# A change to a kernel

A Trainium2 kernel in Tile for eight cores. Each change is traced through the code before it is run; then its result is given, and at the end why.

## The inputs

From the reference program:

~~~python
kernel_name = 'mk_adaln_d1_jaxref_r2_a8e631'
~~~

The reference program's inputs, by name, type and shape, before any split over the cores:

~~~text
L0_attn_x: bfloat16 [2, 4096, 512]
L0_attn_time_maa_x: bfloat16 [512]
L0_attn_time_maa_wkvrg: bfloat16 [5, 512]
L0_attn_tm_w1: bfloat16 [512, 160]
L0_attn_tm_w2: bfloat16 [5, 32, 512]
L0_attn_time_decay: bfloat16 [512]
L0_attn_td_w1: bfloat16 [512, 64]
L0_attn_td_w2: bfloat16 [64, 512]
L0_attn_time_faaaa: bfloat16 [16, 32]
L0_attn_Wr: bfloat16 [512, 512]
L0_attn_Wk: bfloat16 [512, 512]
L0_attn_Wv: bfloat16 [512, 512]
L0_attn_Wg: bfloat16 [512, 512]
L0_attn_Wo: bfloat16 [512, 512]
L0_attn_ln_w: bfloat16 [512]
L0_attn_ln_b: bfloat16 [512]
L0_ffn_w_gate: bfloat16 [1408, 512]
L0_ffn_w_up: bfloat16 [1408, 512]
L0_ffn_w_down: bfloat16 [512, 1408]
L0_c: bfloat16 [2, 512]
L0_wmod: bfloat16 [512, 3072]
~~~

## The kernel

This version passes the check below.

~~~python
import contextlib
import numpy as np
import ml_dtypes
import concourse.bass as bass
from concourse import mybir
A = mybir.AluOpType
F = mybir.ActivationFunctionType
X = mybir.AxisListType.X
BF = mybir.dt.bfloat16
F16 = mybir.dt.float16
F32 = mybir.dt.float32
U16 = mybir.dt.uint16
I32 = mybir.dt.int32
LV = (16, 8, 4, 2)
def input_shard_spec():
    all8 = ("core_a", "core_b", "hbm")
    return {
        "L0_c": ("core_a", None),
        "L0_ffn_w_gate": (all8, None),
        "L0_ffn_w_up": (all8, None),
        "L0_ffn_w_down": (all8, None),
    }
def _decay_sums():
    m = np.zeros((128, 6, 128), np.float32)
    for c in range(4):
        for p in range(32):
            col = c * 32 + p
            for li, l in enumerate(LV):
                mid = (p // (2 * l)) * 2 * l + l
                lo, hi = (p + 1, mid) if p < mid else (mid, p)
                m[c * 32 + lo:c * 32 + hi, li, col] = 1
            m[c * 32:c * 32 + p, 4, col] = 1
            m[c * 32 + p + 1:c * 32 + 32, 5, col] = 1
    d = np.zeros((128, 4), np.float32)
    for c in range(4):
        d[c * 32:c * 32 + 32, c] = 1
    return np.concatenate([m.reshape(128, 768), d], axis=1).astype(ml_dtypes.bfloat16)
def _masks():
    s = np.arange(32)[:, None]
    t = np.arange(32)[None, :]
    ms = []
    for l in LV:
        ms.append(((s // (2 * l)) == (t // (2 * l))) & (s % (2 * l) < l) & (t % (2 * l) >= l))
    return np.tile(np.stack(ms, 1).astype(np.uint16), (4, 1, 1)).copy()
def _near_mask():
    s = np.arange(32)[:, None]
    t = np.arange(32)[None, :]
    m = (s == t) | ((t % 2 == 1) & (s == t - 1))
    return np.tile(m.astype(np.float32), (4, 1)).astype(ml_dtypes.bfloat16)
def _head_ones():
    m = np.zeros((128, 4), np.float32)
    for i in range(4):
        m[32 * i:32 * i + 32, i] = 1
    return m.astype(ml_dtypes.bfloat16)
def _core_table():
    t = np.zeros((8, 16), np.float32)
    for r in range(8):
        for j in range(3):
            t[r, j] = 1.0 if j < r % 4 else 0.0
        t[r, 8] = 0.0 if r % 4 == 0 else 1.0
        t[r, 9 + r // 4] = 1.0
    return t
def kernel(tc, ins, outs):
    nc = tc.nc
    V, S, G, T = nc.vector, nc.scalar, nc.gpsimd, nc.tensor
    g = lambda n: ins["L0_" + n]
    xf = g("attn_x")[:, :, :].rearrange("b t c -> (b t) c")
    outf = outs[0][:, :, :].rearrange("b t c -> (b t) c")
    t_sum = nc.inline_tensor(_decay_sums())
    t_mask = nc.inline_tensor(_masks())
    t_raw = nc.inline_tensor(_near_mask())
    t_ones = nc.inline_tensor(_head_ones())
    t_core = nc.inline_tensor(_core_table())
    t_id = nc.inline_tensor(np.eye(128).astype(ml_dtypes.bfloat16))
    pid = nc.sync.partition_id()
    def bc(ap, shape, axis):
        return ap.unsqueeze(axis).broadcast_to(shape)
    with tc.sbuf_pool(name="keep", bufs=1) as kp, contextlib.ExitStack() as stk:
        ident = kp.tile([128, 128], BF, name="ident")
        identh = kp.tile([128, 128], F16, name="identh")
        rows = kp.tile([40, 128], BF, name="rows")
        def rowload(i, ap, n):
            nc.scalar.dma_start(out=rows[i:i + n, :], in_=ap)
        rowload(0, g("c")[:, :].rearrange("o (k p) -> (o k) p", p=128), 4)
        nc.scalar.dma_start(out=ident[:], in_=t_id[:, :])
        rowload(4, g("attn_time_maa_x")[:].rearrange("(k p) -> k p", p=128), 4)
        rowload(8, g("attn_time_maa_wkvrg")[:, :].rearrange("f (k p) -> (f k) p", p=128), 20)
        rowload(28, g("attn_time_faaaa")[:, :].rearrange("(a b) c -> a (b c)", a=4), 4)
        rowload(32, g("attn_ln_w")[:].rearrange("(k p) -> k p", p=128), 4)
        rowload(36, g("attn_ln_b")[:].rearrange("(k p) -> k p", p=128), 4)
        xts = [kp.tile([128, 2, 512], BF, name=f"xt{q}") for q in range(4)]
        halo = kp.tile([1, 512], BF, name="halo")
        core = kp.tile([128, 16], F32, name="core")
        def xload(q):
            nc.sync.dma_start(out=xts[q][:],
                              in_=xf[bass.ds(pid * 1024 + q * 256, 256), :].rearrange("(g p) c -> p g c", p=128))
        V.tensor_copy(identh[:], ident[:])
        cb1 = kp.tile([128, 512], BF, name="cb1")
        sbb = kp.tile([128, 512], BF, name="sbb")
        gbb = kp.tile([128, 512], BF, name="gbb")
        wo = kp.tile([128, 4, 512], BF, name="wo")
        vec = kp.tile([128, 40], F32, name="vec")
        mhalf = kp.tile([128, 16], F32, name="mhalf")
        G.memset(mhalf[:], -0.5)
        rhat = kp.tile([128, 4, 1024], BF, name="rhat")
        vt = kp.tile([128, 8, 512], BF, name="vt")
        act = kp.tile([128, 8, 512], BF, name="act")
        g2 = kp.tile([128, 4, 1024], BF, name="g2")
        zst = [kp.tile([128, 4, 32, 9], F32, name=f"zst{q}") for q in range(4)]
        V.memset(zst[0][:, :, :, 0], 0.0)
        dch = kp.tile([128, 4, 32], F32, name="dch")
        cum = kp.tile([128, 4, 33], F32, name="cum")
        V.memset(cum[:, :, 0:1], 1.0)
        zer = kp.tile([128, 8], F32, name="zer")
        V.memset(zer[:], 0.0)
        fin = kp.tile([128, 132], F32, name="fin")
        fall = kp.tile([128, 8, 132], F32, name="fall")
        wsend = kp.tile([128, 2112], BF, name="wsend")
        lw = [kp.tile([128, 2, 512], BF, name=f"lw{q}") for q in range(4)]
        kT = [kp.tile([128, 4, 256], BF, name=f"kT{q}") for q in range(4)]
        rT = [kp.tile([128, 4, 256], BF, name=f"rT{q}") for q in range(4)]
        sums = kp.tile([128, 772], BF, name="sums")
        masks = kp.tile([128, 4, 32], U16, name="masks")
        nearm = kp.tile([128, 32], BF, name="nearm")
        ones = kp.tile([128, 4], BF, name="ones")
        onu = kp.tile([128, 4, 4], BF, name="onu")
        def quant(pool, src, P, nb, dst, eng_mul, tg=""):
            am = pool.tile([P, nb], F32, name="q_am" + tg)
            V.tensor_reduce(am[:], src, X, A.max, apply_absolute_value=True)
            sc = pool.tile([P, nb], F32, name="q_sc" + tg)
            V.tensor_scalar(sc[:], am[:], 16384.0 / 6.0, 16384.0 * 1e-12, A.mult, A.max)
            rs = pool.tile([P, nb], F32, name="q_rs" + tg)
            V.reciprocal(rs[:], sc[:])
            y = pool.tile([P, nb, 16], F16, name="q_y" + tg)
            eng_mul.tensor_tensor(y[:], src, bc(rs[:], [P, nb, 16], 2), A.mult)
            yf = y[:].rearrange("p a b -> p (a b)").bitcast(U16)
            V.tensor_scalar(yf, yf, 255.0, None, A.add)
            V.tensor_scalar(yf, yf, 0xFE00, None, A.bitwise_and)
            eng_mul.tensor_tensor(dst, y[:], bc(sc[:], [P, nb, 16], 2), A.mult)
        with tc.sbuf_pool(name="w1", bufs=1, reuse_waits="tile") as w1, \
                tc.psum_pool(name="pb", bufs=1, reuse_waits="tile") as pb, \
                tc.sbuf_pool(name="t2", bufs=2, reuse_waits="tile") as t2:
            def bank(shape=(128, 512), dt=F32, tg="x"):
                return pb.tile(list(shape), dt, name="b" + tg, tag="b" + tg, bufs={"x": 1, "m": 2, "p": 2, "z": 1, "e": 2}[tg])
            def wload(name, eng=nc.sync):
                t = w1.tile([128, 4, 512], BF, name="w_" + name)
                eng.dma_start(out=t[:], in_=g("attn_" + name)[:, :].rearrange("(k p) n -> p k n", p=128))
                return t
            def modload(j):
                t = w1.tile([128, 4, 512], BF, name="wm", bufs=2)
                nc.scalar.dma_start(out=t[:], in_=g("wmod")[:, j * 512:j * 512 + 512].rearrange("(k p) n -> p k n", p=128))
                return t
            xload(0)
            wmods = []
            for j in range(2):
                t = w1.tile([128, 4, 512], BF, name="wm", bufs=2)
                nc.sync.dma_start(out=t[:], in_=g("wmod")[:, j * 512:j * 512 + 512].rearrange("(k p) n -> p k n", p=128))
                wmods.append(t)
            nc.sync.dma_start(out=halo[:], in_=xf[bass.ds((pid * 1024 + 8191) % 8192, 1), :])
            nc.sync.dma_start(out=core[:], in_=t_core[bass.ds(pid, 1), :].broadcast_to([128, 16]))
            tw1 = w1.tile([128, 4, 160], BF, name="tw1")
            nc.sync.dma_start(out=tw1[:], in_=g("attn_tm_w1")[:, :].rearrange("(k p) n -> p k n", p=128))
            tw2 = w1.tile([128, 512], BF, name="tw2")
            nc.sync.dma_start(out=tw2[:], in_=g("attn_tm_w2")[0:4, :, :].rearrange("f a c -> (f a) c"))
            tw2b = w1.tile([32, 512], BF, name="tw2b")
            nc.sync.dma_start(out=tw2b[:], in_=g("attn_tm_w2")[4, :, :])
            td1 = w1.tile([128, 4, 64], BF, name="td1")
            nc.sync.dma_start(out=td1[:], in_=g("attn_td_w1")[:, :].rearrange("(k p) n -> p k n", p=128))
            td2 = w1.tile([65, 512], BF, name="td2")
            nc.sync.dma_start(out=td2[0:64, :], in_=g("attn_td_w2")[:, :])
            nc.sync.dma_start(out=td2[64:65, :], in_=g("attn_time_decay")[:].unsqueeze(0))
            wk = wload("Wk")
            wr = wload("Wr")
            xload(1)
            nc.sync.dma_start(out=sums[:], in_=t_sum[:, :])
            wv = wload("Wv")
            nc.sync.dma_start(out=masks[:], in_=t_mask[:, :, :])
            nc.sync.dma_start(out=nearm[:], in_=t_raw[:, :])
            wgt = wload("Wg")
            xload(2)
            xload(3)
            nc.sync.dma_start(out=wo[:], in_=g("attn_Wo")[:, :].rearrange("(k p) n -> p k n", p=128))
            nc.sync.dma_start(out=ones[:], in_=t_ones[:, :])
            pv = bank((128, 40), BF)
            T.transpose(pv[:], rows[:], ident[0:40, 0:40])
            V.tensor_copy(vec[:], pv[:])
            cT, maax, maa, uu = vec[:, 0:4], vec[:, 4:8], vec[:, 8:28], vec[:, 28:32]
            lnw, lnb = vec[:, 32:36], vec[:, 36:40]
            th = w1.tile([128, 4], F32, name="th")
            S.activation(th[:], cT, F.Tanh, scale=0.5)
            sc2 = w1.tile([128, 4], F32, name="sc2")
            V.scalar_tensor_tensor(sc2[:], th[:], 1.0, cT, A.add, A.mult)
            scb = w1.tile([128, 4, 128], BF, name="scb")
            V.tensor_scalar(scb[:], bc(sc2[:], [128, 4, 128], 2), 0.5, None, A.mult)
            pm = bank((128, 8))
            for j in range(8):
                for k in range(4):
                    T.matmul(pm[:, j:j + 1], lhsT=wmods[j // 4][:, k, (j % 4) * 128:(j % 4) * 128 + 128],
                             rhs=scb[:, k, 0:1], start=(k == 0), stop=(k == 3), skip_group_check=True)
            sa = w1.tile([128, 4], F32, name="sa")
            ca = w1.tile([128, 4], F32, name="ca")
            V.tensor_copy(sa[:], pm[:, 0:4])
            V.tensor_scalar(ca[:], pm[:, 4:8], 1.0, None, A.add)
            V.tensor_tensor(onu[:], bc(ones[:], [128, 4, 4], 1), bc(uu, [128, 4, 4], 2), A.mult)
            tw1x = w1.tile([128, 4, 160], BF, name="tw1x")
            G.tensor_tensor(tw1x[:], tw1[:], bc(maax, [128, 4, 160], 2), A.mult)
            def value_weights():
                wvs = w1.tile([128, 4, 16], F32, name="wvs")
                V.tensor_reduce(wvs[:], wv[:].rearrange("p k (h v) -> p k h v", v=32), X, A.add)
                V.tensor_scalar(wvs[:], wvs[:], 1.0 / 32, None, A.mult)
                G.tensor_tensor(wv[:].rearrange("p k (h v) -> p (k h) v", v=32),
                                wv[:].rearrange("p k (h v) -> p (k h) v", v=32),
                                bc(wvs[:].rearrange("p k h -> p (k h)"), [128, 64, 32], 2), A.subtract)
            def modulation_rows():
                gab = t2.tile([128, 512], BF, name="gab", tag="tg")
                for j, dst in ((3, sbb), (4, cb1), (2, gab), (5, gbb)):
                    wm2 = modload(j)
                    p = bank()
                    for k in range(4):
                        T.matmul(p[:], lhsT=scb[:, k, :], rhs=wm2[:, k, :], start=(k == 0), stop=(k == 3))
                    if j == 3:
                        S.copy(dst[:], p[:])
                    elif j == 4:
                        S.add(dst[:], p[:], 1.0)
                    else:
                        vv = t2.tile([128, 512], F32, name="ww")
                        S.copy(vv[:], p[:])
                        ab = t2.tile([128, 512], BF, name="ab", tag="tg")
                        S.activation(ab[:], p[:], F.Abs)
                        V.tensor_scalar(vv[:], vv[:], 0.0, 0.5, A.is_ge, A.subtract)
                        V.scalar_tensor_tensor(dst[:], ab[:], 0.25, vv[:], A.max, A.mult)
                G.tensor_tensor(wo[:], wo[:], bc(gab[:], [128, 4, 512], 1), A.mult)
                G.tensor_scalar(gbb[:], gbb[:], 2.0, None, A.mult)
            wq = [w1.tile([88, 2, 512], BF, name=f"wq{m}") for m in range(2)]
            wdq = w1.tile([64, 1408], BF, name="wdq")
            def ffn_quant():
                for m, nm in ((0, "gate"), (1, "up")):
                    wg_r = w1.tile([88, 2, 512], BF, name="wg_r", tag="wraw")
                    nc.scalar.dma_start(out=wg_r[:], in_=g("ffn_w_" + nm)[:, :].rearrange("(a p) c -> p a c", p=88))
                    quant(w1, wg_r[:].rearrange("p b (n z) -> p (b n) z", z=16), 88, 64,
                          wq[m][:].rearrange("p b (n z) -> p (b n) z", z=16), G, "w")
                wd_r = w1.tile([64, 1408], BF, name="wd_r", tag="wraw")
                nc.scalar.dma_start(out=wd_r[:], in_=g("ffn_w_down")[:, :])
                quant(w1, wd_r[:].rearrange("p (n z) -> p n z", z=16), 64, 88,
                      wdq[:].rearrange("p (n z) -> p n z", z=16), G, "w")
            def ffn_transposes():
                for m in range(2):
                    for k in range(4):
                        p = bank((128, 176), BF, tg="x")
                        for a in range(2):
                            T.transpose(p[:, a * 88:a * 88 + 88], wq[m][:, a, k * 128:k * 128 + 128], ident[0:88, 0:88])
                        S.copy(wsend[:, m * 704 + k * 176:m * 704 + k * 176 + 176], p[:])
                for k0, k1 in ((0, 6), (6, 11)):
                    p = bank((128, 64 * (k1 - k0)), BF)
                    for k in range(k0, k1):
                        T.transpose(p[:, (k - k0) * 64:(k - k0) * 64 + 64], wdq[:, k * 128:k * 128 + 128], ident[0:64, 0:64])
                    S.copy(wsend[:, 1408 + k0 * 64:1408 + k1 * 64], p[:])
            def ln_stats(src, n, P=128):
                st = t2.tile([P, n, 6], F32, name=f"st{P}")
                mv = t2.tile([P, n, 2], F32, name=f"mv{P}")
                for i in range(n):
                    V.bn_stats(st[:, i, :], src(i))
                for i in range(n):
                    V.bn_aggr(mv[:, i, :], st[:, i, :])
                ve = t2.tile([P, n], F32, name=f"ve{P}")
                G.tensor_scalar(ve[:], mv[:, :, 1], 1e-5, None, A.add)
                rstd = t2.tile([P, n], F32, name=f"rstd{P}")
                G.tensor_tensor(rstd[:], ve[:], mhalf[0:P, 0:n], A.pow)
                return mv, rstd
            def halo_column(dst):
                mv, rstd = ln_stats(lambda i: halo[:], 1, 1)
                hn = t2.tile([1, 512], F16, name="hn", tag="tg")
                V.tensor_scalar(hn[:], halo[:], mv[:, 0, 0:1], rstd[:, 0:1], A.subtract, A.mult)
                ph = bank((128, 4))
                for ct in range(4):
                    T.matmul(ph[:, ct:ct + 1], lhsT=hn[:, ct * 128:ct * 128 + 128], rhs=identh[0:1, 0:1],
                             start=True, stop=True, skip_group_check=True)
                hc = w1.tile([128, 4], F32, name="hc")
                V.tensor_tensor(hc[:], ph[:], ca[:], A.mult)
                V.tensor_tensor(hc[:], hc[:], sa[:], A.add)
                V.tensor_scalar(dst, hc[:], core[:, 8:9], None, A.mult)
            class Q:
                pass
            def front(q, prev):
                o = Q()
                mv, rstd = ln_stats(lambda i: xts[q][:, i, :], 2)
                xn = t2.tile([128, 2, 512], F16, name="xn")
                for i in range(2):
                    V.tensor_scalar(xn[:, i, :], xts[q][:, i, :], mv[:, i, 0:1], rstd[:, i:i + 1], A.subtract, A.mult)
                hT = t2.tile([128, 4, 258], F16, name="hT")
                if prev is None:
                    halo_column(hT[:, :, 1])
                else:
                    G.tensor_copy(hT[:, :, 1], prev.hT[:, :, 257])
                for cp in range(2):
                    pt = bank((128, 2, 256), F16)
                    for c2 in range(2):
                        ct = 2 * cp + c2
                        for i in range(2):
                            T.transpose(pt[:, c2, i * 128:i * 128 + 128], xn[:, i, ct * 128:ct * 128 + 128], identh[:])
                    for c2 in range(2):
                        ct = 2 * cp + c2
                        S.activation(hT[:, ct, 2:258], pt[:, c2, :], F.Identity, scale=ca[:, ct:ct + 1], bias=sa[:, ct:ct + 1])
                o.hT, o.hh = hT, hT[:, :, 2:258]
                sx = t2.tile([128, 4, 256], F16, name="sx")
                o.ins = V.tensor_tensor(sx[:], hT[:, :, 1:257], o.hh, A.subtract)
                o.sx = sx
                o.mA = t2.tile([128, 256], F16, name="mA")
                o.mB = t2.tile([32, 256], F16, name="mB")
                for dst, c0, c1 in ((o.mA, 0, 128), (o.mB, 128, 160)):
                    p = bank((c1 - c0, 256))
                    for k in range(4):
                        T.matmul(p[:], lhsT=tw1[:, k, c0:c1], rhs=o.hh[:, k, :], start=(k == 0), stop=False)
                    for k in range(4):
                        T.matmul(p[:], lhsT=tw1x[:, k, c0:c1], rhs=sx[:, k, :], start=False, stop=(k == 3))
                    S.activation(dst[:], p[:], F.Tanh)
                return o
            def mix(o, f, direct, adder):
                dl = t2.tile([128, 4, 256], F16, name="dl")
                for cp in range(2):
                    p = bank((128, 2, 256), tg="m")
                    for c2 in range(2):
                        ct = 2 * cp + c2
                        if f < 4:
                            T.matmul(p[:, c2, :], lhsT=tw2[32 * f:32 * f + 32, ct * 128:ct * 128 + 128],
                                     rhs=o.mA[32 * f:32 * f + 32, :], start=True, stop=True, skip_group_check=True)
                        else:
                            T.matmul(p[:, c2, :], lhsT=tw2b[:, ct * 128:ct * 128 + 128], rhs=o.mB[:],
                                     start=True, stop=True, skip_group_check=True)
                    for c2 in range(2):
                        ct = 2 * cp + c2
                        bias = maa[:, f * 4 + ct:f * 4 + ct + 1]
                        if direct:
                            V.scalar_tensor_tensor(dl[:, ct, :], p[:, c2, :], bias, o.sx[:, ct, :], A.add, A.mult)
                        else:
                            S.activation(dl[:, ct, :], p[:, c2, :], F.Identity, bias=bias)
                if not direct:
                    V.tensor_tensor(dl[:], dl[:], o.sx[:], A.mult)
                xm = t2.tile([128, 4, 256], F16, name="xm")
                adder.tensor_tensor(xm[:], dl[:], o.hh, A.add)
                return xm
            def proj_w(q, o):
                xw = mix(o, 0, False, V)
                p = bank((64, 256), tg="p")
                for k in range(4):
                    T.matmul(p[:], lhsT=td1[:, k, :], rhs=xw[:, k, :], start=(k == 0), stop=(k == 3))
                tw = t2.tile([65, 256], F16, name="tw")
                G.memset(tw[64:65, :], 1.0)
                S.activation(tw[0:64, :], p[:], F.Tanh)
                for i in range(2):
                    p = bank(tg="p")
                    T.matmul(p[:], lhsT=tw[:, i * 128:i * 128 + 128], rhs=td2[:], start=True, stop=True)
                    ww = t2.tile([128, 512], F32, name="ww")
                    V.tensor_scalar(ww[:], p[:], 30.0, None, A.min)
                    S.activation(lw[q][:, i, :], ww[:], F.Exp)
            def proj(w, xm, t):
                for cp in range(2):
                    p = bank((128, 2, 256), tg="p")
                    for c2 in range(2):
                        ct = 2 * cp + c2
                        for k in range(4):
                            T.matmul(p[:, c2, :], lhsT=w[:, k, ct * 128:ct * 128 + 128], rhs=xm[:, k, :],
                                     start=(k == 0), stop=(k == 3), skip_group_check=True)
                    S.copy(t[:, 2 * cp:2 * cp + 2, :], p[:])
            def proj_k(q, o):
                proj(wk, mix(o, 1, False, V), kT[q])
            def proj_r(q, o):
                proj(wr, mix(o, 3, True, V), rT[q])
                for i in range(2):
                    V.tensor_tensor(rhat[:, :, q * 256 + i * 128:q * 256 + i * 128 + 128], rT[q][:, :, i * 128:i * 128 + 128],
                                    o.ep[i][:, 0], A.mult)
            def proj_v(q, o):
                xv = mix(o, 2, True, V)
                for i in range(2):
                    p = bank(tg="p")
                    for k in range(4):
                        T.matmul(p[:], lhsT=xv[:, k, i * 128:i * 128 + 128], rhs=wv[:, k, :], start=(k == 0), stop=(k == 3))
                    S.copy(vt[:, 2 * q + i, :], p[:])
            def proj_g(q, o):
                xg = mix(o, 4, False, V)
                for cp in range(2):
                    p = bank((128, 2, 256), tg="p")
                    for c2 in range(2):
                        ct = 2 * cp + c2
                        for k in range(4):
                            T.matmul(p[:, c2, :], lhsT=wgt[:, k, ct * 128:ct * 128 + 128], rhs=xg[:, k, :],
                                     start=(k == 0), stop=(k == 3), skip_group_check=True)
                    tg = t2.tile([128, 2, 256], BF, name="tg")
                    S.activation(tg[:], p[:], F.Tanh, scale=0.5)
                    V.scalar_tensor_tensor(g2[:, 2 * cp:2 * cp + 2, q * 256:q * 256 + 256], tg[:], 1.0, p[:], A.add, A.mult)
            def decays(q, o):
                o.ep, o.kt = [], []
                for i in range(2):
                    ep = t2.tile([128, 2, 4, 128], BF, name="ep", bufs=4)
                    for cp in range(2):
                        p = bank((128, 2, 2, 128), tg="e")
                        for c2 in range(2):
                            ct = 2 * cp + c2
                            T.matmul(p[:, c2], lhsT=lw[q][:, i, ct * 128:ct * 128 + 128], rhs=sums[:, 512:768],
                                     start=True, stop=True, skip_group_check=True)
                        S.activation(ep[:, :, 2 * cp:2 * cp + 2, :].rearrange("p a c t -> p c a t"), p[:], F.Exp, scale=-1.0)
                    kh = t2.tile([128, 4, 128], BF, name="kh")
                    V.tensor_tensor(kh[:], kT[q][:, :, i * 128:i * 128 + 128], ep[:, 1], A.mult)
                    p = bank((128, 512), BF, tg="e")
                    for ct in range(4):
                        T.transpose(p[:, ct * 128:ct * 128 + 128], kh[:, ct, :], ident[:])
                    kt = t2.tile([128, 512], BF, name="kt", bufs=4)
                    S.copy(kt[:], p[:])
                    o.ep.append(ep)
                    o.kt.append(kt)
            def states(q, o):
                pd = bank((128, 4, 8), tg="e")
                for i in range(2):
                    for ct in range(4):
                        T.matmul(pd[:, ct, 4 * i:4 * i + 4], lhsT=lw[q][:, i, ct * 128:ct * 128 + 128],
                                 rhs=sums[:, 768:772], start=True, stop=True, skip_group_check=True)
                c0 = 8 * q
                S.activation(dch[:, :, c0:c0 + 8], pd[:], F.Exp, scale=-1.0)
                zt = zst[q]
                for j in range(4):
                    zq = bank((128, 256), tg="z")
                    for i in range(2):
                        for hg in range(4):
                            for h in range(4):
                                f0 = hg * 128 + h * 32
                                T.matmul(zq[32 * h:32 * h + 32, i * 128 + hg * 32:i * 128 + hg * 32 + 32],
                                         lhsT=o.kt[i][32 * j:32 * j + 32, f0:f0 + 32],
                                         rhs=vt[32 * j:32 * j + 32, 2 * q + i, f0:f0 + 32],
                                         start=True, stop=True, skip_group_check=True)
                    S.copy(zt[:].rearrange("p h v c -> p c (h v)")[:, 1 + j:9:4],
                           zq[:].rearrange("p (c x) -> p c x", c=2))
                if q:
                    V.tensor_copy(zt[:, :, :, 0], zst[q - 1][:, :, :, 8])
                dx = t2.tile([128, 4, 32, 9], F32, name="dx", bufs=1)
                G.memset(dx[:, :, :, 0], 0.0)
                G.tensor_copy(dx[:, :, :, 1:9], bc(dch[:, :, c0:c0 + 8], [128, 4, 32, 8], 2))
                fl = lambda t: t[:].rearrange("p h v c -> p (h v c)")
                V.tensor_tensor_scan(fl(zt), fl(dx), fl(zt), 0.0, A.mult, A.add)
                for ct in range(4):
                    V.tensor_tensor_scan(cum[:, ct, c0 + 1:c0 + 9], dch[:, ct, c0:c0 + 8], zer[:],
                                         cum[:, ct, c0:c0 + 1], A.mult, A.add)
            def head(q, o):
                proj_w(q, o)
                proj_k(q, o)
                if q == 0:
                    value_weights()
            f0 = front(0, None)
            head(0, f0)
            f1 = front(1, f0)
            decays(0, f0)
            proj_v(0, f0)
            states(0, f0)
            head(1, f1)
            proj_r(0, f0)
            proj_g(0, f0)
            with tc.issue_after(f1.ins.ins):
                ffn_quant()
            f2 = front(2, f1)
            decays(1, f1)
            proj_v(1, f1)
            states(1, f1)
            head(2, f2)
            proj_r(1, f1)
            proj_g(1, f1)
            f3 = front(3, f2)
            modulation_rows()
            decays(2, f2)
            proj_v(2, f2)
            head(3, f3)
            states(2, f2)
            proj_r(2, f2)
            decays(3, f3)
            proj_v(3, f3)
            states(3, f3)
            V.tensor_copy(fin[:, 0:128].rearrange("p (h v) -> p h v", h=4), zst[3][:, :, :, 8])
            V.tensor_copy(fin[:, 128:132], cum[:, :, 32])
            with tc.collective(replica_groups=[list(range(8))], shared_outs=[fall[:]], sems=1) as cc:
                inc = cc.remote_dma_broadcast_einops(fall[:], fin[:], remote_sem=cc.sems[0], repeat="R p f -> S p R f")
                cc.wait_inc(cc.sems[0], inc, acquire=[fall[:]])
            proj_r(3, f3)
            ffn_transposes()
            proj_g(2, f2)
            proj_g(3, f3)
        s1 = stk.enter_context(tc.sbuf_pool(name="s1", bufs=1, reuse_waits="tile"))
        wall = s1.tile([128, 8, 2112], BF, name="wall")
        x1s = [s1.tile([128, 512], BF, name=f"x1{i}") for i in range(8)]
        hqs = [s1.tile([128, 512], BF, name=f"hq{i}") for i in range(8)]
        with tc.sbuf_pool(name="s2", bufs=2, reuse_waits="tile") as s2, \
                tc.psum_pool(name="pz", bufs=1, reuse_waits="tile") as pz, tc.psum_pool(name="pe", bufs=1, reuse_waits="tile") as pe:
            cs3 = s2.tile([128, 3, 132], F32, name="cs3", bufs=1)
            V.tensor_scalar(cs3[:], fall[:, 0:3, :], core[:, 9:10], None, A.mult)
            V.scalar_tensor_tensor(cs3[:], fall[:, 4:7, :], core[:, 10:11], cs3[:], A.mult, A.add)
            dm = s2.tile([128, 3, 4], F32, name="dm", bufs=1)
            V.tensor_scalar(dm[:], cs3[:, :, 128:132], 1.0, None, A.subtract)
            V.tensor_tensor(dm[:], dm[:], bc(core[:, 0:3], [128, 3, 4], 2), A.mult)
            V.tensor_scalar(dm[:], dm[:], 1.0, None, A.add)
            sin = s2.tile([128, 4, 32], F32, name="sin", bufs=1)
            c3 = lambda j: cs3[:, j, 0:128].rearrange("p (h v) -> p h v", h=4)
            V.tensor_scalar(sin[:], c3(0), core[:, 0:1], None, A.mult)
            for j in range(1, 3):
                V.tensor_tensor(sin[:], sin[:], bc(dm[:, j, :], [128, 4, 32], 2), A.mult)
                V.scalar_tensor_tensor(sin[:], c3(j), core[:, j:j + 1], sin[:], A.mult, A.add)
            sib = s2.tile([128, 4, 128], BF, name="sib", bufs=1)
            V.memset(sib[:], 0.0)
            for i in range(4):
                V.tensor_copy(sib[32 * i:32 * i + 32, :, 32 * i:32 * i + 32], sin[32 * i:32 * i + 32])
            sbd = [s2.tile([128, 4, 4, 128], BF, name=f"sbd{z}", bufs=1) for z in range(2)]
            for t in sbd:
                G.memset(t[:].rearrange("p c h v -> p (c h v)").bitcast(F32), 0.0)
            with tc.collective(replica_groups=[list(range(8))], shared_outs=[wall[:]], sems=1) as cc:
                inc = cc.remote_dma_broadcast_einops(wall[:], wsend[:], remote_sem=cc.sems[0], repeat="R p f -> S p R f")
                cc.wait_inc(cc.sems[0], inc, acquire=[wall[:]])
            near = [[s2.tile([128, 4, 128], BF, name=f"{n}{z}", bufs=1) for n in ("p0e", "p0o", "p1")] for z in range(2)]
            for t in near[0] + near[1]:
                G.memset(t[:].rearrange("p a b -> p (a b)").bitcast(F32), 0.0)
            def bank(shape=(128, 512), dt=F32, tg="e"):
                return pe.tile(list(shape), dt, name="z" + tg, tag="z" + tg, bufs=2 if tg == "e" else 1)
            def rsqrt(x, n):
                r = s2.tile([128, n], F32, name="rsq_r")
                u = s2.tile([128, n], F32, name="rsq_u")
                V.tensor_scalar(r[:].bitcast(I32), x[:].bitcast(I32), 1, None, A.logical_shift_right)
                V.tensor_scalar(r[:].bitcast(I32), r[:].bitcast(I32), -1, 0x5F3759DF, A.mult, A.add)
                for _ in range(2):
                    V.scalar_tensor_tensor(u[:], r[:], -0.5, r[:], A.mult, A.mult)
                    V.tensor_tensor(u[:], u[:], x[:], A.mult)
                    V.scalar_tensor_tensor(r[:], u[:], 1.5, r[:], A.add, A.mult)
                return r
            levs = {}
            def scores(gi):
                q, pr = gi // 2, gi % 2
                tk = pr * 128
                kk, rr = kT[q][:, :, tk:tk + 128], rT[q][:, :, tk:tk + 128]
                e = s2.tile([128, 4, 4, 128], BF, name="e")
                for ct in range(4):
                    p = bank((128, 4, 128), tg="e")
                    T.matmul(p[:], lhsT=lw[q][:, pr, ct * 128:ct * 128 + 128], rhs=sums[:, 0:512], start=True, stop=True)
                    S.activation(e[:, :, ct, :], p[:], F.Exp, scale=-1.0)
                p0e, p0o, p1 = near[gi % 2]
                ev, od = slice(0, 128, 2), slice(1, 128, 2)
                G.tensor_tensor(p0e[:, :, ev], kk[:, :, ev], rr[:, :, ev], A.mult)
                G.tensor_tensor(p0o[:, :, od], kk[:, :, od], rr[:, :, od], A.mult)
                G.tensor_tensor(p1[:, :, ev], kk[:, :, ev], rr[:, :, od], A.mult)
                c = bank((128, 4, 2, 4), tg="e")
                for hg in range(4):
                    T.matmul(c[:, hg, 0, :], lhsT=p0e[:, hg, :], rhs=onu[:, hg, :], start=True, stop=True, skip_group_check=True)
                    T.matmul(c[:, hg, 1, :], lhsT=p0o[:, hg, :], rhs=onu[:, hg, :], start=True, stop=False, skip_group_check=True)
                    T.matmul(c[:, hg, 1, :], lhsT=p1[:, hg, :], rhs=ones[:], start=False, stop=True, skip_group_check=True)
                cs = s2.tile([128, 4, 4, 2], BF, name="cs")
                S.copy(cs[:], c[:].rearrange("p h z i -> p i h z"))
                av = act[:, gi, :].rearrange("p (h b z) -> p h b z", h=16, z=2)
                G.tensor_tensor(av, nearm[:].rearrange("p (b z) -> p b z", z=2).unsqueeze(1).broadcast_to([128, 16, 16, 2]),
                                cs[:].rearrange("p i h z -> p (i h) z").unsqueeze(2).broadcast_to([128, 16, 16, 2]), A.mult)
                Ls = levs[gi] = []
                for li, l in enumerate(LV):
                    L = s2.tile([128, 4, 128], BF, name=f"L{li}")
                    sp = lambda ap: ap.rearrange("p c (b z) -> p c b z", z=2 * l)
                    V.tensor_tensor(sp(L[:])[:, :, :, 0:l], sp(kk)[:, :, :, 0:l], sp(e[:, li])[:, :, :, 0:l], A.mult)
                    V.tensor_tensor(sp(L[:])[:, :, :, l:2 * l], sp(rr)[:, :, :, l:2 * l], sp(e[:, li])[:, :, :, l:2 * l], A.mult)
                    Ls.append(L)
            def grams(gi):
                Ls = levs.pop(gi)
                z = pz.tile([128, 4, 512], F32, name="q", tag="q")
                for li in range(4):
                    for hg in range(4):
                        for j in range(4):
                            for i in range(4):
                                x = Ls[li][32 * i:32 * i + 32, hg, 32 * j:32 * j + 32]
                                T.matmul(z[32 * j:32 * j + 32, i, 128 * li + 32 * hg:128 * li + 32 * hg + 32],
                                         lhsT=x, rhs=x, start=True, stop=True, skip_group_check=True)
                av = act[:, gi, :].rearrange("p (i h t) -> p i h t", i=4, h=4)
                for li in range(4):
                    V.copy_predicated(av, masks[:, li, :].unsqueeze(1).unsqueeze(1).broadcast_to([128, 4, 4, 32]),
                                      z[:, :, li * 128:li * 128 + 128].rearrange("p i (h t) -> p i h t", h=4))
            def stage_y(gi):
                y = bank(tg="y")
                sb = sbd[gi % 2]
                for i in range(4):
                    S.copy(sb[32 * i:32 * i + 32, :, :, 32 * i:32 * i + 32],
                           zst[gi // 2][32 * i:32 * i + 32, :, :, 4 * (gi % 2):4 * (gi % 2) + 4].rearrange("p h v c -> p c h v"))
                rin = s2.tile([128, 4, 4, 32], BF, name="rin")
                gin = G.tensor_tensor(rin[:], rhat[:, :, gi * 128:gi * 128 + 128].rearrange("p h (c t) -> p h c t", t=32),
                                bc(cum[:, :, 4 * gi:4 * gi + 4], [128, 4, 4, 32], 3), A.mult)
                for i in range(4):
                    for hg in range(4):
                        c0 = hg * 128 + i * 32
                        for j in range(4):
                            T.matmul(y[32 * j:32 * j + 32, c0:c0 + 32],
                                     lhsT=act[32 * j:32 * j + 32, gi, i * 128 + hg * 32:i * 128 + hg * 32 + 32],
                                     rhs=vt[32 * j:32 * j + 32, gi, c0:c0 + 32],
                                     start=(i == 0 and hg == 0), stop=False, skip_group_check=True)
                for hg in range(4):
                    for j in range(4):
                        T.matmul(y[32 * j:32 * j + 32, hg * 128:hg * 128 + 128],
                                 lhsT=rhat[:, hg, gi * 128 + 32 * j:gi * 128 + 32 * j + 32], rhs=sb[:, j, hg, :],
                                 start=False, stop=False, skip_group_check=True)
                for hg in range(4):
                    T.matmul(y[:, hg * 128:hg * 128 + 128],
                             lhsT=rin[:, hg].rearrange("p c t -> p (c t)"), rhs=sib[:, hg, :],
                             start=False, stop=True, skip_group_check=True)
                sq = s2.tile([128, 512], BF, name="sq")
                S.activation(sq[:], y[:], F.Square)
                ss = s2.tile([128, 16], F32, name="ss")
                V.tensor_reduce(ss[:], sq[:].rearrange("p (h v) -> p h v", v=32), X, A.add)
                sv = s2.tile([128, 16], F32, name="sv")
                V.tensor_scalar(sv[:], ss[:], 1.0 / 32, 1e-5, A.mult, A.add)
                rs16 = rsqrt(sv, 16)
                yn = s2.tile([128, 512], BF, name="yn")
                yi[:] = [gin, V.tensor_tensor(yn[:].rearrange("p (h v) -> p h v", v=32), y[:].rearrange("p (h v) -> p h v", v=32),
                                bc(rs16[:], [128, 16, 32], 2), A.mult)]
                return yn
            def stage_o(gi, yn):
                p = bank((128, 4, 128), BF, tg="o")
                for ct in range(4):
                    T.transpose(p[:, ct, :], yn[:, ct * 128:ct * 128 + 128], ident[:])
                yT = s2.tile([128, 4, 128], BF, name="yT")
                for ct in range(4):
                    S.activation(yT[:, ct, :], p[:, ct, :], F.Identity, scale=lnw[:, ct:ct + 1], bias=lnb[:, ct:ct + 1])
                V.tensor_tensor(yT[:], yT[:], g2[:, :, gi * 128:gi * 128 + 128], A.mult)
                o = bank(tg="o")
                for ct in range(4):
                    T.matmul(o[:], lhsT=yT[:, ct, :], rhs=wo[:, ct, :], start=(ct == 0), stop=False)
                T.matmul(o[:], lhsT=ident[:], rhs=xts[gi // 2][:, gi % 2, :], start=False, stop=True)
                x1 = x1s[gi]
                S.copy(x1[:], o[:])
                st = s2.tile([128, 6], F32, name="st_b")
                mv = s2.tile([128, 2], F32, name="mv_b")
                V.bn_stats(st[:], x1[:])
                V.bn_aggr(mv[:], st[:])
                ve = s2.tile([128, 1], F32, name="ve_b")
                G.tensor_scalar(ve[:], mv[:, 1:2], 1e-5, None, A.add)
                rs = s2.tile([128, 1], F32, name="rs_b")
                G.tensor_tensor(rs[:], ve[:], mhalf[:, 0:1], A.pow)
                h2 = s2.tile([128, 512], F16, name="h2")
                V.tensor_scalar(h2[:], x1[:], mv[:, 0:1], rs[:, 0:1], A.subtract, A.mult)
                V.tensor_tensor(h2[:], h2[:], cb1[:], A.mult)
                V.tensor_tensor(h2[:], h2[:], sbb[:], A.add)
                hq = hqs[gi]
                quant(s2, h2[:].rearrange("p (n z) -> p n z", z=16), 128, 32,
                      hq[:].rearrange("p (n z) -> p n z", z=16), G, "h")
            yn, yi = {}, []
            scores(0)
            for s in range(10):
                if s < 8:
                    grams(s)
                if 1 <= s < 9:
                    yn[s - 1] = stage_y(s - 1)
                if s < 7:
                    scores(s + 1)
                if s >= 2:
                    stage_o(s - 2, yn.pop(s - 2))
        with tc.sbuf_pool(name="s3", bufs=2, reuse_waits="tile") as s2, \
                tc.psum_pool(name="pg", bufs=4, reuse_waits="tile") as pg, tc.psum_pool(name="pf", bufs=1, reuse_waits="tile") as pf:
            def trp(n, tg, bufs=1):
                return pf.tile([128, n, 128], BF, name="trp" + tg, tag="trp" + tg, bufs=bufs)
            def stage_gu(gi):
                p = trp(4, "h")
                for ct in range(4):
                    T.transpose(p[:, ct, :], hqs[gi][:, ct * 128:ct * 128 + 128], ident[:])
                hqT = s2.tile([128, 4, 128], BF, name="hqT")
                S.copy(hqT[:], p[:])
                hid = s2.tile([128, 1408], BF, name="hid")
                for c in range(4):
                    pgt = pg.tile([128, 352], F32, name="gu", tag="gu")
                    put = pg.tile([128, 352], F32, name="gu", tag="gu")
                    for k in range(4):
                        T.matmul(pgt[:].rearrange("p (r n) -> p r n", r=2), lhsT=hqT[:, k, :],
                                 rhs=wall[:, 2 * c:2 * c + 2, k * 176:k * 176 + 176], start=(k == 0), stop=(k == 3))
                    for k in range(4):
                        T.matmul(put[:].rearrange("p (r n) -> p r n", r=2), lhsT=hqT[:, k, :],
                                 rhs=wall[:, 2 * c:2 * c + 2, 704 + k * 176:704 + k * 176 + 176],
                                 start=(k == 0), stop=(k == 3))
                    sl = s2.tile([128, 352], BF, name="sl")
                    S.activation(sl[:], pgt[:], F.Silu)
                    V.tensor_tensor(hid[:, c * 352:c * 352 + 352], sl[:], put[:], A.mult)
                hd = s2.tile([128, 1408], BF, name="hd", bufs=3)
                quant(s2, hid[:].rearrange("p (n z) -> p n z", z=16), 128, 88,
                      hd[:].rearrange("p (n z) -> p n z", z=16), G, "d")
                return hd
            def stage_dn(gi, hd):
                hdT = s2.tile([128, 11, 128], BF, name="hdT")
                for a, b in ((0, 6), (6, 11)):
                    p = trp(b - a, "d", 2)
                    for k in range(a, b):
                        T.transpose(p[:, k - a, :], hd[:, k * 128:k * 128 + 128], ident[:])
                    S.copy(hdT[:, a:b, :], p[:])
                o = pf.tile([128, 512], F32, name="d", tag="d")
                for k in range(11):
                    T.matmul(o[:].rearrange("p (r n) -> p r n", r=8), lhsT=hdT[:, k, :],
                             rhs=wall[:, :, 1408 + k * 64:1408 + k * 64 + 64], start=(k == 0), stop=False)
                T.matmul(o[:], lhsT=ident[:], rhs=x1s[gi][:], start=False, stop=True)
                xo = s2.tile([128, 512], BF, name="xo")
                S.copy(xo[:], o[:])
                og = s2.tile([128, 8, 512], BF, name="og", bufs=2)
                with tc.collective(replica_groups=[list(range(8))], shared_outs=[og[:]], sems=1) as cc:
                    inc = cc.remote_dma_broadcast_einops(og[:], xo[:], remote_sem=cc.sems[0],
                                                         repeat="R p f -> S p R f")
                    cc.wait_inc(cc.sems[0], inc, acquire=[og[:]])
                nc.sync.dma_start(out=outf.rearrange("(r a p) c -> p r a c", r=8, p=128)[:, :, gi, :], in_=og[:])
            wdv = wall[:, :, 1408:2112].rearrange("p r (k n) -> p k r n", n=64)
            hd = {}
            for s in range(9):
                if s < 8:
                    hd[s] = stage_gu(s)
                if s == 0:
                    for k in range(11):
                        V.tensor_tensor(wdv[:, k], wdv[:, k], gbb[:].rearrange("p (r n) -> p r n", n=64), A.mult)
                if s:
                    stage_dn(s - 1, hd.pop(s - 1))
~~~

## The check

Each version is built for the chip and then run in the instruction-level simulator with its race detector on. The run must end, and the outputs must be finite and agree with the reference within bounds. A version can fail by a data race, a semaphore race, a deadlock, NaN or inf, wrong values, a read of memory that it has not written, or a refusal by the build. The simulator fills memory that was never written with NaN and refuses most reads of bytes that still belong to an earlier tile. Tile gives a tile its slot at its first write; tiles of one tag take their slots in the order in which the code first writes them, while other ready work may be reordered; a deadlock over slots is found when the kernel is built.

## Change 1, to the kernel above

~~~diff
--- before.py
+++ after.py
@@ -104,7 +104,6 @@
         G.memset(mhalf[:], -0.5)
         rhat = kp.tile([128, 4, 1024], BF, name="rhat")
         vt = kp.tile([128, 8, 512], BF, name="vt")
-        act = kp.tile([128, 8, 512], BF, name="act")
         g2 = kp.tile([128, 4, 1024], BF, name="g2")
         zst = [kp.tile([128, 4, 32, 9], F32, name=f"zst{q}") for q in range(4)]
         V.memset(zst[0][:, :, :, 0], 0.0)
@@ -483,7 +482,7 @@
             proj_g(3, f3)
         s1 = stk.enter_context(tc.sbuf_pool(name="s1", bufs=1, reuse_waits="tile"))
         wall = s1.tile([128, 8, 2112], BF, name="wall")
-        x1s = [s1.tile([128, 512], BF, name=f"x1{i}") for i in range(8)]
+        x1s = [xts[i // 2][:, i % 2, :] for i in range(8)]
         hqs = [s1.tile([128, 512], BF, name=f"hq{i}") for i in range(8)]
         with tc.sbuf_pool(name="s2", bufs=2, reuse_waits="tile") as s2, \
                 tc.psum_pool(name="pz", bufs=1, reuse_waits="tile") as pz, tc.psum_pool(name="pe", bufs=1, reuse_waits="tile") as pe:
@@ -510,6 +509,10 @@
             with tc.collective(replica_groups=[list(range(8))], shared_outs=[wall[:]], sems=1) as cc:
                 inc = cc.remote_dma_broadcast_einops(wall[:], wsend[:], remote_sem=cc.sems[0], repeat="R p f -> S p R f")
                 cc.wait_inc(cc.sems[0], inc, acquire=[wall[:]])
+            lbd = s2.tile([128, 4, 2048], BF, name="lbd", bufs=1)
+            abd = s2.tile([128, 4, 512], BF, name="abd", bufs=1)
+            for t in (lbd, abd):
+                G.memset(t[:].rearrange("p c h -> p (c h)").bitcast(F32), 0.0)
             near = [[s2.tile([128, 4, 128], BF, name=f"{n}{z}", bufs=1) for n in ("p0e", "p0o", "p1")] for z in range(2)]
             for t in near[0] + near[1]:
                 G.memset(t[:].rearrange("p a b -> p (a b)").bitcast(F32), 0.0)
@@ -525,7 +528,7 @@
                     V.tensor_tensor(u[:], u[:], x[:], A.mult)
                     V.scalar_tensor_tensor(r[:], u[:], 1.5, r[:], A.add, A.mult)
                 return r
-            levs = {}
+            levs, acts = {}, {}
             def scores(gi):
                 q, pr = gi // 2, gi % 2
                 tk = pr * 128
@@ -545,32 +548,34 @@
                     T.matmul(c[:, hg, 0, :], lhsT=p0e[:, hg, :], rhs=onu[:, hg, :], start=True, stop=True, skip_group_check=True)
                     T.matmul(c[:, hg, 1, :], lhsT=p0o[:, hg, :], rhs=onu[:, hg, :], start=True, stop=False, skip_group_check=True)
                     T.matmul(c[:, hg, 1, :], lhsT=p1[:, hg, :], rhs=ones[:], start=False, stop=True, skip_group_check=True)
-                cs = s2.tile([128, 4, 4, 2], BF, name="cs")
-                S.copy(cs[:], c[:].rearrange("p h z i -> p i h z"))
-                av = act[:, gi, :].rearrange("p (h b z) -> p h b z", h=16, z=2)
+                cs = s2.tile([128, 16, 2], BF, name="cs")
+                S.copy(cs[:].rearrange("p (h i) z -> p h i z", i=4), c[:].rearrange("p h z i -> p h i z"))
+                act = acts[gi] = s2.tile([128, 512], BF, name="act")
+                av = act[:].rearrange("p (h b z) -> p h b z", h=16, z=2)
                 G.tensor_tensor(av, nearm[:].rearrange("p (b z) -> p b z", z=2).unsqueeze(1).broadcast_to([128, 16, 16, 2]),
-                                cs[:].rearrange("p i h z -> p (i h) z").unsqueeze(2).broadcast_to([128, 16, 16, 2]), A.mult)
-                Ls = levs[gi] = []
+                                cs[:].unsqueeze(2).broadcast_to([128, 16, 16, 2]), A.mult)
+                L = levs[gi] = s2.tile([128, 4, 4, 128], BF, name="L")
                 for li, l in enumerate(LV):
-                    L = s2.tile([128, 4, 128], BF, name=f"L{li}")
                     sp = lambda ap: ap.rearrange("p c (b z) -> p c b z", z=2 * l)
-                    V.tensor_tensor(sp(L[:])[:, :, :, 0:l], sp(kk)[:, :, :, 0:l], sp(e[:, li])[:, :, :, 0:l], A.mult)
-                    V.tensor_tensor(sp(L[:])[:, :, :, l:2 * l], sp(rr)[:, :, :, l:2 * l], sp(e[:, li])[:, :, :, l:2 * l], A.mult)
-                    Ls.append(L)
+                    V.tensor_tensor(sp(L[:, li])[:, :, :, 0:l], sp(kk)[:, :, :, 0:l], sp(e[:, li])[:, :, :, 0:l], A.mult)
+                    V.tensor_tensor(sp(L[:, li])[:, :, :, l:2 * l], sp(rr)[:, :, :, l:2 * l], sp(e[:, li])[:, :, :, l:2 * l], A.mult)
+                for i in range(4):
+                    nc.sync.dma_start(out=lbd[32 * i:32 * i + 32, i], in_=L[32 * i:32 * i + 32].rearrange("p l h t -> p (l h t)"))
             def grams(gi):
-                Ls = levs.pop(gi)
-                z = pz.tile([128, 4, 512], F32, name="q", tag="q")
+                L = levs.pop(gi)
+                act = acts[gi]
                 for li in range(4):
+                    z = pz.tile([128, 512], F32, name="q", tag="q", bufs=3)
                     for hg in range(4):
                         for j in range(4):
-                            for i in range(4):
-                                x = Ls[li][32 * i:32 * i + 32, hg, 32 * j:32 * j + 32]
-                                T.matmul(z[32 * j:32 * j + 32, i, 128 * li + 32 * hg:128 * li + 32 * hg + 32],
-                                         lhsT=x, rhs=x, start=True, stop=True, skip_group_check=True)
-                av = act[:, gi, :].rearrange("p (i h t) -> p i h t", i=4, h=4)
-                for li in range(4):
-                    V.copy_predicated(av, masks[:, li, :].unsqueeze(1).unsqueeze(1).broadcast_to([128, 4, 4, 32]),
-                                      z[:, :, li * 128:li * 128 + 128].rearrange("p i (h t) -> p i h t", h=4))
+                            f0 = li * 512 + hg * 128 + 32 * j
+                            T.matmul(z[32 * j:32 * j + 32, hg * 128:hg * 128 + 128], lhsT=L[:, li, hg, 32 * j:32 * j + 32],
+                                     rhs=lbd[:, :, f0:f0 + 32], start=True, stop=True, skip_group_check=True)
+                    V.copy_predicated(act[:].rearrange("p (h t) -> p h t", t=32),
+                                      masks[:, li, :].unsqueeze(1).broadcast_to([128, 16, 32]),
+                                      z[:].rearrange("p (h t) -> p h t", t=32))
+                for j in range(4):
+                    nc.sync.dma_start(out=abd[32 * j:32 * j + 32, j], in_=act[32 * j:32 * j + 32])
             def stage_y(gi):
                 y = bank(tg="y")
                 sb = sbd[gi % 2]
@@ -580,14 +585,11 @@
                 rin = s2.tile([128, 4, 4, 32], BF, name="rin")
                 gin = G.tensor_tensor(rin[:], rhat[:, :, gi * 128:gi * 128 + 128].rearrange("p h (c t) -> p h c t", t=32),
                                 bc(cum[:, :, 4 * gi:4 * gi + 4], [128, 4, 4, 32], 3), A.mult)
-                for i in range(4):
-                    for hg in range(4):
-                        c0 = hg * 128 + i * 32
-                        for j in range(4):
-                            T.matmul(y[32 * j:32 * j + 32, c0:c0 + 32],
-                                     lhsT=act[32 * j:32 * j + 32, gi, i * 128 + hg * 32:i * 128 + hg * 32 + 32],
-                                     rhs=vt[32 * j:32 * j + 32, gi, c0:c0 + 32],
-                                     start=(i == 0 and hg == 0), stop=False, skip_group_check=True)
+                for h in range(16):
+                    c0 = h * 32
+                    T.matmul(y[:, c0:c0 + 32], lhsT=abd[:, :, c0:c0 + 32], rhs=vt[:, gi, c0:c0 + 32],
+                             start=(h == 0), stop=False, skip_group_check=True)
+                acts.pop(gi)
                 for hg in range(4):
                     for j in range(4):
                         T.matmul(y[32 * j:32 * j + 32, hg * 128:hg * 128 + 128],
@@ -621,17 +623,17 @@
                     T.matmul(o[:], lhsT=yT[:, ct, :], rhs=wo[:, ct, :], start=(ct == 0), stop=False)
                 T.matmul(o[:], lhsT=ident[:], rhs=xts[gi // 2][:, gi % 2, :], start=False, stop=True)
                 x1 = x1s[gi]
-                S.copy(x1[:], o[:])
+                S.copy(x1, o[:])
                 st = s2.tile([128, 6], F32, name="st_b")
                 mv = s2.tile([128, 2], F32, name="mv_b")
-                V.bn_stats(st[:], x1[:])
+                V.bn_stats(st[:], x1)
                 V.bn_aggr(mv[:], st[:])
                 ve = s2.tile([128, 1], F32, name="ve_b")
                 G.tensor_scalar(ve[:], mv[:, 1:2], 1e-5, None, A.add)
                 rs = s2.tile([128, 1], F32, name="rs_b")
                 G.tensor_tensor(rs[:], ve[:], mhalf[:, 0:1], A.pow)
                 h2 = s2.tile([128, 512], F16, name="h2")
-                V.tensor_scalar(h2[:], x1[:], mv[:, 0:1], rs[:, 0:1], A.subtract, A.mult)
+                V.tensor_scalar(h2[:], x1, mv[:, 0:1], rs[:, 0:1], A.subtract, A.mult)
                 V.tensor_tensor(h2[:], h2[:], cb1[:], A.mult)
                 V.tensor_tensor(h2[:], h2[:], sbb[:], A.add)
                 hq = hqs[gi]
@@ -687,7 +689,7 @@
                 for k in range(11):
                     T.matmul(o[:].rearrange("p (r n) -> p r n", r=8), lhsT=hdT[:, k, :],
                              rhs=wall[:, :, 1408 + k * 64:1408 + k * 64 + 64], start=(k == 0), stop=False)
-                T.matmul(o[:], lhsT=ident[:], rhs=x1s[gi][:], start=False, stop=True)
+                T.matmul(o[:], lhsT=ident[:], rhs=x1s[gi], start=False, stop=True)
                 xo = s2.tile([128, 512], BF, name="xo")
                 S.copy(xo[:], o[:])
                 og = s2.tile([128, 8, 512], BF, name="og", bufs=2)
~~~

### Trace

1. The diff, hunk by hunk.
 - Hunk 1 drops the `keep` tile `act` [128, 8, 512], which is 8192 bytes a partition.
 - Hunk 2 replaces eight `x1s` tiles with views `xts[i // 2][:, i % 2, :]`.
 - Hunk 3 adds `lbd` [128, 4, 2048] and `abd` [128, 4, 512], both `bufs=1`, zeroed by Pool.
 - Hunk 4 adds the dictionary `acts`.
 - Hunk 5 reshapes `cs`, makes `act` a two-slot `s2` tile per group, merges four L tiles into one `L`, adds four DMAs from `L` to `lbd`, gives `z` one bank with `bufs=3`, runs 128-row gram matmuls, and adds four DMAs from `act` to `abd`.
 - Hunk 6 replaces 64 small matmuls in `stage_y` with 16 matmuls reading `abd`.
 - Hunks 7 and 8 use `x1` as an access pattern instead of a tile.
 - The driving loop `for s in range(10)` lies in no hunk.

2. Does SBUF still fit? The growth is 16384 + 4096 + 2048 bytes, less 8192 + 8192, so 6144 more in the second phase. The sums below round each tile up to 32 bytes.
 - `keep`: ident, identh and rows 768; xts 8192; halo 1024; core 64; cb1, sbb and gbb 3072; wo 4096; vec 160; mhalf 64; rhat, vt and g2 24576; zst 18432; dch 512; cum 544; zer 32; fin 544; fall and wsend 8448; lw, kT and rT 24576; sums 1568; masks 256; nearm 64; ones and onu 64. That gives 97056.
 - `s1`: wall 33792 and hqs 8192, so 41984.
 - `s2` single: cs3 1600, dm 64, sin 512, sib 1024, sbd 8192, lbd 16384, abd 4096, near 6144, so 38016.
 - `s2` double: e 4096, cs 64, act 1024, L 4096, rin 1024, sq 1024, four small 64s 256, yn and yT 2048, four statistics tiles 128, h2 1024, q_am, q_sc and q_rs 384, q_y 1024. That is 16192, doubled 32384.
 - The total is 209440. The Trainium skill's SBUF page gives about 208 KiB usable, so about 3,400 bytes remain. It fits, narrowly.

3. Do the PSUM banks fit? `q` takes 3, `ze` 2, `zy` 1 and `zo` 1, which is 7 of 8. Each new `z` [128, 512] F32 is exactly one 2 KiB bank.

4. Is the `x1s` aliasing sound? In `stage_o`, `rhs=xts[gi // 2][:, gi % 2, :]` is read by the last matmul into `o`, and `S.copy(x1, o[:])` then overwrites those bytes. The copy needs `o`, hence that matmul, to be complete. The other readers of `xts` are in `front`, long before. `stage_dn` reads `x1s[gi]` with no `[:]`, which matches a view. For gi=0, 3 and 7 the views are xts[0] half 0, xts[1] half 1 and xts[3] half 1, all distinct. Closed.

5. Does the head order agree between `cs`, `z` and `vt`? `cs` is viewed as `p (h i) z`, so a head is 4·hg + i. In `grams`, `rhs=lbd[:, :, f0:f0 + 32]` has columns (i, t), and the output goes to `z[32 * j:32 * j + 32, hg * 128:hg * 128 + 128]`, so column hg·128 + 32i + t is again head 4·hg + i. `f0 = li * 512 + hg * 128 + 32 * j` matches the flattening `p (l h t)`: li=3, hg=3, j=3 gives 2016 to 2048, the last columns. Block i of `lbd` is non-zero only on partitions 32i to 32i+31, so the 128-row contraction picks out one head. In `stage_y` head h uses `c0 = h * 32`, the same channel as the old hg·128 + 32i. Consistent.

6. Are the accumulation flags right? Each gram matmul uses `start=True` and accumulates nothing later, so clearing the bits of bank and quadrant does no harm. For `y`, the h=0 matmul writes all four quadrants with `start=True`, which clears the whole bank there. Later matmuls find clear bits on new columns and overwrite, and the `rhat` and `rin` matmuls then add. This agrees with the skill's PSUM page on `first_mm`.

7. Are the new operands legal? `lhsT=L[:, li, hg, 32 * j:32 * j + 32]` is 128 rows by 32 columns and goes to partitions 32j, a legal column tile. `lhsT=abd[:, :, c0:c0 + 32]` is a stationary operand in two free dimensions, 4 by 32 with step 512. The Trainium skill does not say that a stationary operand must have one dimension, so a small builder risk stays open. The matmul pairs a flat output with a 3-D `rhs`; the kernel already pairs a 3-D `p[:]` with the flat `sums[:, 0:512]`. The memset views hold 8192 and 2048 BF16 elements, both even for the F32 bitcast.

8. Who writes `lbd` before it is read? Pool zeroes all of it, and `scores(gi)` fills the four diagonal blocks by DMA. The order is `scores(0)`; s=0: `grams(0)`, `scores(1)`; s=1: `grams(1)`, `stage_y(0)`, `scores(2)`. Each `grams(g)` follows `scores(g)` and precedes `scores(g+1)`, so one buffer is enough. Tile orders the DMAs against the matmuls.

9. Who writes `abd` before each read? The writer is the end of `grams(gi)`: `nc.sync.dma_start(out=abd[32 * j:32 * j + 32, j], in_=act[32 * j:32 * j + 32])`. The reader is `stage_y(gi)`: `lhsT=abd[:, :, c0:c0 + 32], rhs=vt[:, gi, c0:c0 + 32]`. The loop runs `grams(s)` first, then `stage_y(s - 1)`.
 - s=0: `grams(0)` puts group 0 into `abd`. No `stage_y` runs.
 - s=1: `grams(1)` puts group 1 into the same `abd`. Then `stage_y(0)` multiplies group 1's scores by `vt[:, 0]`.
 - s=4: `grams(4)` overwrites, then `stage_y(3)` reads group 4.
 - s=7: `grams(7)` overwrites, then `stage_y(6)` reads group 7.
 - s=8: no `grams`, and `stage_y(7)` reads group 7, correctly.

 Does anything keep group s−1 apart? `abd` is one tile allocated once with `bufs=1`, and its index has no `gi`. `acts[gi]` distinguishes the groups, but `stage_y` only pops that entry and never reads it.

10. Could this be a race instead? Tile orders conflicting accesses in program order. `stage_y(0)` waits for the DMAs of `grams(1)`, and the DMAs of `grams(2)` wait for the matmuls of `stage_y(0)`. Every access is ordered; the data simply belongs to the next group. The two `act` slots are also safe, since `act(s+1)` reuses the slot of `act(s-1)`, whose DMAs Tile tracks.

11. Is the error large enough? Seven of eight 128-token groups on each core get their within-chunk scores from other tokens. The bytes are finite, so no NaN arises. `yn` is normalised per head, then multiplied by `g2` and `wo`, whose gate has magnitude at least 0.125, and it also feeds the FFN. That is far beyond rounding.

12. Weighing: the `abd` overwrite is certain on every schedule and gives ordered, finite, wrong results. The lesser risks are a refusal of the 3-D stationary operand and the narrow SBUF margin. The forecast is wrong values.

Verdict before the run: it gives wrong values (chance of passing: 4 in 100).

### Result

The version was refused by the build.

~~~text
AssertionError: matmul: the stationary operand (lhsT) lowers to [[2048, 128], [512, 4], [1, 32]], which must be a [K, M] pattern with exactly one free dimension (got 3 dims including the partition dim); slice or rearrange lhsT so its free dims merge (the compiler back end: "RHS AP can only have one free dimension")
~~~

## Trying a fix

The message refuses a stationary operand that lowers to `[[2048, 128], [512, 4], [1, 32]]`. Its row of 2048 elements is that of `abd` [128, 4, 512], and `lhsT=abd[:, :, c0:c0 + 32]` takes four runs of 32, 512 apart. They cannot merge, because the change stored `abd` block first and head second. The stationary slices of `L` have one free dimension, so only `abd` is concerned. Storing each head as 128 adjacent columns, ordered block then token, supplies the pattern and keeps the 16 matmuls. Step 8 of the trace left this builder risk open in step 7's operand only by implication; step 9 holds on a second fault. The DMAs in `grams(s)` fill the one `abd` before `stage_y(s - 1)` reads it. They belong at the start of `stage_y`, reading the two-slot `act`.

~~~diff
--- before.py
+++ after.py
@@ -511,5 +511,5 @@
                 cc.wait_inc(cc.sems[0], inc, acquire=[wall[:]])
             lbd = s2.tile([128, 4, 2048], BF, name="lbd", bufs=1)
-            abd = s2.tile([128, 4, 512], BF, name="abd", bufs=1)
+            abd = s2.tile([128, 16, 128], BF, name="abd", bufs=1)
             for t in (lbd, abd):
                 G.memset(t[:].rearrange("p c h -> p (c h)").bitcast(F32), 0.0)
@@ -575,7 +575,9 @@
                                       masks[:, li, :].unsqueeze(1).broadcast_to([128, 16, 32]),
                                       z[:].rearrange("p (h t) -> p h t", t=32))
+            def stage_y(gi):
+                act = acts.pop(gi)
                 for j in range(4):
-                    nc.sync.dma_start(out=abd[32 * j:32 * j + 32, j], in_=act[32 * j:32 * j + 32])
-            def stage_y(gi):
+                    nc.sync.dma_start(out=abd[32 * j:32 * j + 32, :, 32 * j:32 * j + 32],
+                                      in_=act[32 * j:32 * j + 32].rearrange("p (h t) -> p h t", t=32))
                 y = bank(tg="y")
                 sb = sbd[gi % 2]
@@ -588,7 +590,6 @@
                 for h in range(16):
                     c0 = h * 32
-                    T.matmul(y[:, c0:c0 + 32], lhsT=abd[:, :, c0:c0 + 32], rhs=vt[:, gi, c0:c0 + 32],
+                    T.matmul(y[:, c0:c0 + 32], lhsT=abd[:, h, :], rhs=vt[:, gi, c0:c0 + 32],
                              start=(h == 0), stop=False, skip_group_check=True)
-                acts.pop(gi)
                 for hg in range(4):
                     for j in range(4):
~~~

`abd[:, h, :]` has one free dimension of 128, and column 32j+t meets output partition 32j+t. `stage_y(gi)` now fills `abd` from its own group; Tile holds those DMAs until the matmuls of `stage_y(gi - 1)` end. `act` of group gi is last read before `scores(gi + 2)` first writes its slot. The sizes are unchanged, so the roughly 3,400 bytes left in step 2 remain the main risk, beside a pattern refusal that the first one hid. A pass is likely. Chance of passing: 85 in 100.

The patched version passed the check.

The run confirms that the three hunks together pass; the patched version was not run on a chip. The patch cures the fault for the check and keeps the 16 matmuls. The moved DMAs were not tested alone. The paragraph that opens this section misplaces the builder risk: step 7 itself says "a small builder risk stays open"; step 8 concerns who writes `lbd`.

## Why change 1 failed

The rule comes from the message: the free dimensions of a stationary operand must merge into one. Before the change, `stage_y` took `act[32 * j:32 * j + 32, gi, i * 128 + hg * 32:i * 128 + hg * 32 + 32]`, a single run. The index `gi` also kept the groups apart, so a later `grams` could not replace scores that an earlier group's `stage_y` had yet to read.

On a chip. The build refuses this version, so no program exists and nothing reaches a chip.

The trace in hindsight. Step 7 failed. It named the operand, "a stationary operand in two free dimensions, 4 by 32 with step 512", and left it as a "small builder risk". It then turned to other operands and the memset views, and did not settle the stationary one.

The printed passing code held a clue: `lhsT=rin[:, hg].rearrange("p c t -> p (c t)")` is flattened to one free dimension, and every other `lhsT` there has one free dimension, while `rhs` slices such as `wall[:, 2 * c:2 * c + 2, ...]` stay split.

Step 12 then ranked wrong values first, although a refusal by the build precedes any run. Step 9's overwrite follows from the code as written but was never run, because the build stopped first; the patched version does not have it. Step 11's estimate of the error was not run either.

A recount of step 2 gives the same 209440 bytes, and the patched version, whose tile sizes are the same, passed.

To carry over. When a change makes a matmul's stationary operand a slice across blocks, lower it by hand to steps and counts and see whether the free dimensions merge into one. A split pattern accepted for `rhs` says nothing about `lhsT`.
